# A change to a kernel

A Trainium2 kernel in raw Bass. Each change is traced through the code before it is run; then its result is given, and at the end why.

## The inputs

From the reference program:

~~~python
kernel_name = 'mk_sandwich_d2_jaxref_r4_fe0d1c'
~~~

The reference program's inputs, by name, type and shape:

~~~text
L0_attn_X: float32 [8, 512, 256]
L0_attn_Wq: float32 [512, 256]
L0_attn_Wk: float32 [512, 256]
L0_attn_Wv: float32 [512, 256]
L0_attn_Wo: float32 [256, 512]
L0_attn_lq1: float32 [16, 16]
L0_attn_lk1: float32 [16, 16]
L0_attn_lq2: float32 [16, 16]
L0_attn_lk2: float32 [16, 16]
L0_attn_rms_scale: float32 [32]
L0_ffn_wqkv: float32 [2, 256, 1536]
L0_ffn_q_scale: float32 [2, 64]
L0_ffn_k_scale: float32 [2, 64]
L0_ffn_wo: float32 [2, 512, 256]
L0_ffn_ln_g: float32 [2, 256]
L0_ffn_ln_b: float32 [2, 256]
L0_ffn_w1: float32 [2, 256, 1364]
L0_ffn_b1: float32 [2, 1364]
L0_ffn_w2: float32 [2, 682, 256]
L0_ffn_b2: float32 [2, 256]
L1_attn_Wqk_t: float32 [256, 256]
L1_attn_Wv_t: float32 [256, 256]
L1_attn_Wo_t: float32 [256, 256]
L1_attn_tau_t: float32 [16, 1, 1]
L1_attn_Wqk_c: float32 [256, 256]
L1_attn_Wv_c: float32 [256, 256]
L1_attn_Wo_c: float32 [256, 256]
L1_attn_tau_c: float32 [8, 1, 1]
L1_attn_ln1_w: float32 [256]
L1_attn_ln1_b: float32 [256]
L1_attn_ln2_w: float32 [256]
L1_attn_ln2_b: float32 [256]
L1_attn_gamma1: float32 [256]
L1_attn_gamma2: float32 [256]
L1_ffn_gate_w: float32 [256, 8]
L1_ffn_w1: float32 [8, 256, 512]
L1_ffn_b1: float32 [8, 512]
L1_ffn_ln1_g: float32 [8, 512]
L1_ffn_ln1_b: float32 [8, 512]
L1_ffn_w2: float32 [8, 512, 256]
L1_ffn_b2: float32 [8, 256]
L1_ffn_ln_g: float32 [256]
L1_ffn_ln_b: float32 [256]
~~~

## The kernel

This version passes the check below. Parts that the changes do not touch are left out, as marked.

~~~python
import concourse.bass as bass
from concourse import mybir
from contextlib import ExitStack
fp32 = mybir.dt.float32
fp32r = mybir.dt.float32r
bf16 = mybir.dt.bfloat16
ALU = mybir.AluOpType
ACT = mybir.ActivationFunctionType
AX = mybir.AxisListType
B, N, D = 8, 512, 256
P = 128
NT = N // P
# ... lines 13 to 30 left out
        self.sem = nc.alloc_semaphore(name=name)
        ctx.semaphores.append(self.sem)
        self.per_batch = per_batch
    def at(self, b, k):
        b, ahead = b if isinstance(b, tuple) else (b, 0)
        return b * self.per_batch + (ahead * self.per_batch + k)
# ... lines 37 to 52 left out
        last = nc.vector.bn_stats(stats[:, t, :], src)
    link(last, standing=passed)
    for t in range(len(srcs)):
        last = nc.vector.bn_aggr(mv[:, t, :], stats[:, t, :])
    return last
class InverseRoots:
# ... lines 59 to 70 left out
    def wait(self, eng, b, k):
        eng.wait_ge(self.ready.sem, self.ready.at(b, k + 1))
def normalise(nc, dst, src, mv, rstd, t):
    return nc.vector.tensor_scalar(dst, src, mv[:, t, 0:1], rstd[:, t:t + 1], ALU.subtract, ALU.mult)
def column(vec, p=P):
    return vec.rearrange("(n p) -> p n", p=p)
def differential_attention(nc, side, ident, x_dram, out_dram, normed_dram, wq, wk, wv, wo, lam_vecs, rms_scale, con):
# ... lines 78 to 112 left out
    sb, signal, ctx = own.sb, own.flag, own.ctx
    def run(following):
# ... lines 115 to 162 left out
        stored, normed_stored = signal("stored", 16), signal("normed_stored", 16)
# ... lines 164 to 210 left out
        def _(sp):
# ... lines 212 to 235 left out
            def store(b):
                sp.wait_ge(y_ready.sem, y_ready.at(b, 1))
                sp.dma_start(out_v[b], x_res[:, :, :]).then_inc(stored.sem, 16)
                standing_wait(sp, stored.sem, stored.at(b, 16), passed.sem)
# ... lines 240 to 585 left out
        def _(dve):
# ... lines 587 to 639 left out
            def norm_heads(b, j):
                roots_o.wait(dve, b, j)
# ... lines 642 to 663 left out
            def norm_output(b, t):
                if t == 0:
                    roots_y.wait(dve, b, 0)
                last = normalise(nc, y[:, t, :], y[:, t, :], mv_y, rstd_y, t)
# ... lines 668 to 673 left out
            def norm_last(b):
                roots_sum.wait(dve, b, 0)
                for t in range(NT):
                    last = normalise(nc, y[:, t, :], x_res[:, t, :], mv_y, rstd_y, t)
# ... lines 678 to 739 left out
            def before():
                for t in range(NT):
                    input_stats(0, t)
                roots_in.wait(dve, 0, 0)
                for t in range(NT):
                    last = normalise(nc, h[:, t, :], x_in[:, t, :], mv, rstd, t)
# ... lines 746 to 758 left out
def window_attention(nc, side, ident, x_dram, out_dram, layer, w, con):
# ... lines 760 to 783 left out
    sb, signal, ctx = own.sb, own.flag, own.ctx
# ... lines 785 to 804 left out
    def run(following):
# ... lines 806 to 830 left out
        res_loaded, stored = signal("res_loaded", 16), signal("stored", 16)
# ... lines 832 to 858 left out
        def _(sp):
# ... lines 860 to 872 left out
            def store(after):
                b = after - 1
                standing_wait(sp, y_ready.sem, y_ready.at(after, 0), passed.sem)
                sp.dma_start(out_v[b], out_sb[:, :, :]).then_inc(stored.sem, 16)
# ... lines 877 to 883 left out
            sp.sem_inc(stored.sem, 16)
# ... lines 885 to 892 left out
            sp.wait_ge(stored.sem, 16 * B)
# ... lines 894 to 1169 left out
        def _(dve):
# ... lines 1171 to 1203 left out
            def add_residual(after, half):
                b = ref(after, -1)
                dve.wait_ge(y_psum.sem, y_psum.at(b, half + 1))
                if half == 0:
                    dve.wait_ge(res_loaded.sem, res_loaded.at(b, 16))
                    dve.wait_ge(stored.sem, stored.at(after, 0))
# ... lines 1210 to 1256 left out
def gated_ffn(nc, side, ident, y_dram, x_dram, out_dram, layer, w, con, cleared=None):
# ... lines 1258 to 1264 left out
    sb, signal, ctx = own.sb, own.flag, own.ctx
# ... lines 1266 to 1268 left out
    out_sb, yn = sb("out", [P, NT, D]), sb("yn", [P, NT, D])
# ... lines 1270 to 1282 left out
    loaded, stored = signal("loaded", 3 * 16), signal("stored", 16)
# ... lines 1284 to 1300 left out
    for lo, n, at in ((0, 0, 0), (HID, 1, G_AT)):
# ... lines 1302 to 1338 left out
    def norm_input(dve, b):
        roots_in.wait(dve, b, 0)
        for t in range(NT):
            last = normalise(nc, hn[:, t, :], shifted[:, t, :], mv, rstd, t)
# ... lines 1343 to 1347 left out
    def run(following):
# ... lines 1349 to 1354 left out
        def _(sp):
            def store(b):
# ... lines 1357 to 1360 left out
                sp.dma_start(out_v[b], out_sb[:, :, :]).then_inc(stored.sem, 16)
                sp.wait_ge(stored.sem, stored.at(b, 16))
# ... lines 1363 to 1391 left out
        def _(pool):
            def norm_output(b):
                roots.step(pool, b, 0, rstd_y[:, :], mv_y[:, :, 1], EPS, neg_half[:, :])
                pool.wait_ge(roots.ready.sem, roots.ready.at(b, 1))
                if b >= 1:
                    pool.wait_ge(stored.sem, stored.at(b - 1, 16))
                for t in range(NT):
                    last = nc.gpsimd.tensor_scalar(out_sb[:, t, :], yn[:, t, :], mv_y[:, t, 0:1], rstd_y[:, t:t + 1],
# ... lines 1400 to 1491 left out
        def _(dve):
            dve.wait_ge(weights_in.sem, 16 * len(loads))
            def output_stats(b):
                row_stats(nc, Order(dve, out_order, b), [yn[:, t, :] for t in range(NT)], stats_y, mv_y,
# ... lines 1496 to 1504 left out
            def add_output(b):
                dve.wait_ge(y_psum.sem, y_psum.at(b, 1))
                dve.wait_ge(biased.sem, biased.at(b, 1))
                if LAST:
                    if b >= 1:
                        dve.wait_ge(normed.sem, normed.at(b - 1, 1))
                    nc.vector.tensor_tensor(yn[:, :, :], y_res[:, :, :], ps_y[:, :, :], ALU.add).then_inc(y_taken.sem, 1)
                    dve.wait_ge(y_taken.sem, y_taken.at(b, 1))
                else:
                    if b >= 1:
                        dve.wait_ge(stored.sem, stored.at(b - 1, 16))
# ... lines 1516 to 1536 left out
            def norm_last(b):
                roots.wait(dve, b, 0)
                out = following.handed
                for t in range(NT):
                    last = normalise(nc, out[:, t, :], yn[:, t, :], mv_y, rstd_y, t)
# ... lines 1542 to 1551 left out
def diffusion_attention(nc, side, ident, x_dram, out_dram, w, con):
# ... lines 1553 to 1614 left out
    sb, signal, ctx = own.sb, own.flag, own.ctx
# ... lines 1616 to 1712 left out
        last = nc.vector.bn_stats(stats_in[:, t, :], x_in[:, t, :])
# ... lines 1714 to 1733 left out
    def run(following):
# ... lines 1735 to 1764 left out
        res_loaded, stored = signal("res_loaded", 16), signal("stored", 16)
# ... lines 1766 to 1801 left out
        def _(sp):
# ... lines 1803 to 1818 left out
            def store(b):
                standing_wait(sp, y_ready.sem, y_ready.at(b, 1), passed.sem)
                sp.dma_start(out_v[b], x_res[:, :, :]).then_inc(stored.sem, 16)
                standing_wait(sp, stored.sem, stored.at(b, 16), passed.sem)
# ... lines 1823 to 2273 left out
        def _(dve):
# ... lines 2275 to 2350 left out
            def norm_between(b, prior):
                roots.wait(dve, b, 0)
                if prior:
                    dve.wait_ge(hT2_psum.sem, hT2_psum.at(ref(b, -1), KD))
                for t in range(NT):
                    last = normalise(nc, hn2[:, t, :], h[:, t, :], mv, rstd, t)
# ... lines 2357 to 2453 left out
            def norm_last(b):
                roots.wait(dve, b, 1)
                for t in range(NT):
                    last = normalise(nc, y[:, t, :], h[:, t, :], mv, rstd, t)
# ... lines 2458 to 2469 left out
def expert_mixture(nc, side, ident, x_dram, out_dram, sorted_dram, mixed_dram, w, con):
# ... lines 2471 to 2479 left out
    sb, signal, ctx = own.sb, own.flag, own.ctx
# ... lines 2481 to 2541 left out
    def norm_input(dve, b):
        roots_in.wait(dve, b - EARLY, 0)
        for t in range(NT):
            last = normalise(nc, h[b][:, t, 1:D + 1], x[b][:, t, :], mv_in, rstd_in, t)
# ... lines 2546 to 2560 left out
        last = nc.vector.bn_stats(early_stats[:, t, :], lent_x[c % 2][:, t, :])
# ... lines 2562 to 2569 left out
    def early_norm(dve, c, half):
        if half == 0:
# ... lines 2572 to 2574 left out
            early_roots.wait(dve, c, 0)
            nc.vector.tensor_copy(lent_h[c][:, :, 0], goals[:, tiles(c)])
        for t in (2 * half, 2 * half + 1):
            last = normalise(nc, lent_h[c][:, t, 1:D + 1], lent_x[c % 2][:, t, :], early_mv[:, c, :, :],
# ... lines 2579 to 2658 left out
        if first == 0:
            pool.wait_ge(early_placed.sem, early_placed.at(c, 1))
        for n in range(first, last):
            nc.gpsimd.indirect_dma_start(sorted_dram[:, :], bass.IndirectOffsetOnAxis(ap=place[:, c, n:n + 1], axis=0),
                                         lent_h[c][:, n % NT, :], None).then_inc(early_sorted.sem, 16)
    def early_landed(sp):
        sp.wait_ge(early_sorted.sem, early_sorted.at(EARLY, 0))
    def run(following):
        for b in range(B):
            if b != EARLY:
                x[b], h[b] = x[b] or sb(f"x{b}", [P, NT, D]), sb(f"h{b}", [P, NT, D + 2])
        LATE = B - EARLY
        hT = sb("hT", [P, 2, KD, N])
        logits, best = sb("logits", [P, NT, E]), sb("best", [P, NT, 8])
        index = sb("index", [P, NT, 8], mybir.dt.uint32)
        index_f = sb("index_f", [P, 2, NT])
        picks, chosen = sb("picks", [P, B, 2, NT, E]), sb("chosen", [P, 2, NT, E])
        slots, picked = sb("slots", [P, NT, E]), sb("picked", [P, 2, NT, E])
        place_f = sb("place_f", [P, B, 2 * NT])
        total = sb("total", [P, E])
        over, blocks = sb("over", [P, E, TILES]), sb("blocks", [P, E])
        summed, ends = sb("summed", [P, E, E]), sb("ends", [P, E])
        done = sb("done", [P, BLOCKS, E])
        expert_f, behind = sb("expert_f", [P, BLOCKS]), sb("behind", [1, BLOCKS])
        row_f = sb("row_f", [1, BLOCKS])
        plan_f, plan = sb("plan_f", [1, 2, BLOCKS]), sb("plan", [1, 2, BLOCKS], mybir.dt.int32)
        rows = sb("rows", [P, HOLD, D + 2])
        goal_f, goal = sb("goal_f", [P, 2 * HOLD]), sb("goal", [P, 2 * HOLD], mybir.dt.uint32)
        rT = sb("rT", [P, 2, KD, P])
        w1 = sb("w1", [P, HOLD, KD * H])
        w2 = sb("w2", [P, HOLD, KH * D + 2 * KH])
        b1, b2 = sb("b1", [P, E * H]), sb("b2", [P, E * D])
        z, zn = sb("z", [P, 2, H]), sb("zn", [P, 2, H])
        gT = sb("gT", [P, 2, KH, P])
        y = sb("y", [P, HOLD, D])
        stats, mv, rstd = sb("stats", [P, 2, 6]), sb("mv", [P, 2, 2]), sb("rstd", [P, 2, 1])
        got = sb("got", [P, 3, NT, 2, D])
        yn, last_norm = sb("yn", [P, 2, NT, D]), sb("last_norm", [P, 2, NT, D])
        ln_g, ln_b = sb("ln_g", [P, D]), sb("ln_b", [P, D])
        stats_out, mv_out, rstd_out = (sb("stats_out", [P, 2, NT, 6]), sb("mv_out", [P, NT, 2]), sb("rstd_out", [P, NT]))
        mv_sum, rstd_sum = sb("mv_sum", [P, 2, NT, 2]), sb("rstd_sum", [P, 2, NT])
        neg_mean, shift = sb("neg_mean", [P, NT]), sb("shift", [P, NT])
        ps_z, ps_t, ps_h, ps_y = ([ctx.enter_context(nc.psum_tensor(f"d_ps_{name}{i}", [P, H], fp32)) for i in range(2)]
                                  for name in "zthy")
        biases_in = signal("biases_in")
        x_again, h_again = signal("x_again", 16), signal("h_again")
        hT_psum, hT_ready = signal("hT_psum", KD), signal("hT_ready", KD)
        gates_psum, gates_read = signal("gates_psum"), signal("gates_read")
        select_order, counted = signal("select_order", 4), signal("counted", NT)
        pair_ready, exp_ready = signal("pair_ready"), signal("exp_ready")
        rank_psum, rank_read = signal("rank_psum"), signal("rank_read")
        slot_order, place_ready = signal("slot_order", 6), signal("place_ready")
        total_psum, plan_order, plan_ready = signal("total_psum"), signal("plan_order"), signal("plan_ready")
        numbered, paired = signal("numbered"), signal("paired")
        sorted_in = signal("sorted_in", 2 * NT * 16)
        rows_in, w1_in, w2_in, y_stored = ([signal(f"{name}{i}", 16) for i in range(HOLD)]
                                           for name in ("rows_in", "w1_in", "w2_in", "y_stored"))
        rT_psum, rT_ready = signal("rT_psum"), signal("rT_ready")
        z_psum, z_read, z_linked = signal("z_psum"), signal("z_read"), signal("z_linked")
        roots = InverseRoots(ctx, nc, "d_roots", 1)
        zn_ready, znT_psum, g_ready = signal("zn_ready"), signal("znT_psum"), signal("g_ready")
        y_psum, y_ready = signal("y_psum"), signal("y_ready")
        goal_added, goal_ready = signal("goal_added"), signal("goal_ready")
        got_in, weighted, sum_psum = [signal(f"got_in{i}", 16) for i in range(3)], signal("weighted", 2), signal("sum_psum")
        first_half, first_added = signal("first_half", 16), signal("first_added", 2)
        sum_linked, out_linked, scaled_once, out_scaled = signal("sum_linked"), signal("out_linked"), signal("scaled_once"), signal("out_scaled")
        roots_sum, roots_out = InverseRoots(ctx, nc, "d_roots_sum", 1), InverseRoots(ctx, nc, "d_roots_out", 1)
        mean_taken, shifted, out_normed, out_ready = (signal("mean_taken"), signal("shifted"), signal("out_normed"),
                                                      signal("out_ready"))
        stored = [signal(f"stored{i}", 16) for i in range(2)]
        sums = lambda b, t: h[0][:, t, 1:D + 1] if b == 0 else (ps_z, ps_t, ps_h, ps_y)[b % 4][t // 2][:, t % 2 * D:(t % 2 + 1) * D]
        biases = [(b1[:, :], w["b1"].rearrange("e h -> (e h)").partition_broadcast(P)),
                  (b2[:, :], w["b2"].rearrange("e d -> (e d)").partition_broadcast(P)),
                  (ln_g[:, :], w["ln_g"].partition_broadcast(P)), (ln_b[:, :], w["ln_b"].partition_broadcast(P))]
        block = ctx.enter_context(nc.Block())
        @block.sync
        def _(sp):
            for b in range(EARLY + 1, B - 1):
                sp.wait_ge(x_loaded.sem, x_loaded.at(b - 1 - EARLY, 16))
                sp.dma_start(x[b][:, :, :], x_v[b]).then_inc(x_loaded.sem, 16)
            for dst, src in biases:
                sp.dma_start(dst, src).then_inc(biases_in.sem, 16)
            def load_first(j):
                if j >= HOLD:
                    sp.wait_ge(z_psum.sem, z_psum.at(j - HOLD, 1))
                e = sp.value_load(plan[0:1, 0, j:j + 1], min_val=0, max_val=E - 1)
                sp.dma_start(w1[:, j % HOLD, :], w["first"][bass.ds(e, 1), :, :].rearrange("e p n -> (e p) n"))\
                  .then_inc(w1_in[j % HOLD].sem, 16)
            def load_rows(j):
                if j >= HOLD:
                    sp.wait_ge(goal_added.sem, goal_added.at(j - HOLD, 1))
                row = sp.value_load(plan[0:1, 1, j:j + 1], min_val=0, max_val=SPARE)
                sp.dma_start(rows[:, j % HOLD, :], sorted_dram[bass.ds(row, P), :]).then_inc(rows_in[j % HOLD].sem, 16)
            def load_second(j):
                if j >= HOLD:
                    sp.wait_ge(y_psum.sem, y_psum.at(j - HOLD, 1))
                e = sp.value_load(plan[0:1, 0, j:j + 1], min_val=0, max_val=E - 1)
                sp.dma_start(w2[:, j % HOLD, :], w["second"][bass.ds(e, 1), :, :].rearrange("e p n -> (e p) n"))\
                  .then_inc(w2_in[j % HOLD].sem, 16)
            def load_again(b):
                if b:
                    sp.wait_ge(x_again.sem, x_again.at(b, 0))
                sp.dma_start(x[b][:, :, :], x_v[b]).then_inc(x_again.sem, 16)
            sp.wait_ge(plan_ready.sem, 1)
            for j in range(HOLD):
                load_first(j)
            sp.wait_ge(sorted_in.sem, sorted_in.at(LATE, 0))
            for s in range(BLOCKS + 2):
                if HOLD <= s < BLOCKS:
                    load_first(s)
                if s < BLOCKS:
                    load_rows(s)
                if 0 <= s - 2 < BLOCKS:
                    load_second(s - 2)
                if s % 16 == 8 and s // 16 < EARLY:
                    load_again(s // 16)
            def load_results(b):
                if b == 3:
                    sp.wait_ge(first_added.sem, 2)
                elif b > 3:
                    sp.wait_ge(sum_psum.sem, sum_psum.at(b - 4, 1))
                elif b == 1:
                    sp.wait_ge(got_in[0].sem, got_in[0].at(1, 0))
                lo = HOLD * P + 2 * b * N
                results = mixed_dram[lo:lo + 2 * N, :].rearrange("(t p k) d -> p t k d", p=P, k=2)
                parts = slice(0, NT // 2) if b == 0 else slice(0, NT)
                sp.dma_start(got[:, b % 3, parts, :, :], results[:, parts, :, :]).then_inc(got_in[b % 3].sem, 16)
            for i in range(HOLD):
                sp.wait_ge(y_stored[i].sem, y_stored[i].at((BLOCKS - 1 - i) // HOLD, 16))
            for b in range(B):
                load_results(b)
            for i in range(2):
                sp.wait_ge(stored[i].sem, stored[i].at(B // 2, 0))
        @block.gpsimd
        def _(pool):
            def scatter(b):
                pool.wait_ge(place_ready.sem, place_ready.at(b - EARLY, 1))
                for n in range(2 * NT):
                    nc.gpsimd.indirect_dma_start(
                        sorted_dram[:, :], bass.IndirectOffsetOnAxis(ap=place[:, b, n:n + 1], axis=0),
                        h[b][:, n % NT, :], None).then_inc(sorted_in.sem, 16)
            def find_goals(j):
                if j == 0:
                    pool.wait_ge(plan_ready.sem, 1)
                pool.wait_ge(rows_in[j % HOLD].sem, rows_in[j % HOLD].at(j // HOLD, 16))
                to = slice(j % GOALS, j % GOALS + 1)
                nc.gpsimd.tensor_scalar(goal_f[:, to], rows[:, j % HOLD, D + 1:D + 2], expert_f[:, j:j + 1],
                                        rows[:, j % HOLD, 0:1], ALU.is_equal, ALU.add).then_inc(goal_added.sem, 1)
                pool.wait_ge(goal_added.sem, goal_added.at(j, 1))
                if j >= GOALS:
                    pool.wait_ge(y_stored[j % HOLD].sem, y_stored[j % HOLD].at(j // HOLD - 1, 0))
                at = TILES + j % HOLD
                nc.gpsimd.tensor_scalar(goal[:, to], goal_f[:, to], goals[:, at:at + 1], None, ALU.max)\
                  .then_inc(goal_ready.sem, 1)
            def send(j):
                pool.wait_ge(y_ready.sem, y_ready.at(j, 1))
                pool.wait_ge(goal_ready.sem, goal_ready.at(j, 1))
                if j >= HOLD:
                    pool.wait_ge(y_stored[j % HOLD].sem, y_stored[j % HOLD].at(j // HOLD, 0))
                nc.gpsimd.indirect_dma_start(
                    mixed_dram[:, :], bass.IndirectOffsetOnAxis(ap=goal[:, j % GOALS:j % GOALS + 1], axis=0),
                    y[:, j % HOLD, :], None).then_inc(y_stored[j % HOLD].sem, 16)
            pool.wait_ge(numbered.sem, 1)
            for s in range(LATE + 2):
                if 0 < s < LATE:
                    roots_in.step(pool, s, 0, rstd_in[:, :], mv_in[:, :, 1], EPS, neg_half[:, :])
                if s >= 2:
                    scatter(EARLY + s - 2)
            for j in range(2):
                find_goals(j)
            for s in range(BLOCKS + 3):
                if s < BLOCKS:
                    roots.step(pool, s, 0, rstd[:, s % 2, :], mv[:, s % 2, 1:2], EPS, neg_half[:, 0:1])
                if 0 <= s - 3:
                    send(s - 3)
                if s + 2 < BLOCKS:
                    find_goals(s + 2)
            nc.gpsimd.drain()
            def root_of_sum(b):
                roots_sum.step(pool, b, 0, rstd_sum[:, b % 2, :], mv_sum[:, b % 2, :, 1], EPS, neg_half[:, :])
            def root_of_output(b):
# ... lines 2840 to 2845 stand in the diff
                nc.gpsimd.tensor_tensor(shift[:, :], neg_mean[:, :], rstd_out[:, :], ALU.mult).then_inc(shifted.sem, 1)
            def add_input(b):
                pool.wait_ge(out_normed.sem, out_normed.at(b, 1))
                nc.gpsimd.tensor_tensor(last_norm[:, b % 2, :, :], last_norm[:, b % 2, :, :], x[b][:, :, :], ALU.add)\
                  .then_inc(out_ready.sem, 1)
            for s in range(B + 2):
                if s < B:
# ... lines 2853 to 2859 stand in the diff
            pe.wait_ge(gates_in.sem, 16 * len(gates))
            def turn_input(b):
                n = b - EARLY
                pe.wait_ge(h_ready.sem, h_ready.at(n, 1))
                for k in range(KD):
                    if n >= 2:
                        pe.wait_ge(hT_ready.sem, hT_ready.at(n - 2, k + 1))
                    for t in range(NT):
                        last = nc.tensor.transpose((ps_z, ps_t)[b % 2][k][:, t * P:(t + 1) * P],
                                                   h[b][:, t, 1 + k * P:1 + (k + 1) * P], ident[:, :])
                    last.then_inc(hT_psum.sem, 1)
            def weigh_gates(b):
                n = b - EARLY
                pe.wait_ge(hT_ready.sem, hT_ready.at(n, KD))
                if n >= 2:
                    pe.wait_ge(gates_read.sem, gates_read.at(n - 2, 1))
                for t in range(NT):
                    for k in range(KD):
                        last = nc.tensor.matmul(ps_y[b % 2][:, t * E:(t + 1) * E], hT[:, b % 2, k, t * P:(t + 1) * P],
                                                gate_w[:, k, :], start=k == 0, stop=k == KD - 1)
                last.then_inc(gates_psum.sem, 1)
            def rank(b):
                n = b - EARLY
                pe.wait_ge(counted.sem, counted.at(n, NT))
                if n >= 2:
                    pe.wait_ge(rank_read.sem, rank_read.at(n - 2, 1))
                nc.tensor.matmul(ps_h[b % 2][:, 0:NT * E], before_me[:, :],
                                 chosen[:, b % 2, :, :].rearrange("p t e -> p (t e)"), start=True, stop=False)
                nc.tensor.matmul(ps_h[b % 2][:, 0:NT * E], ones[:, :],
                                 counts[:, tiles(b), :].rearrange("p t e -> p (t e)"), start=False, stop=True)\
                  .then_inc(rank_psum.sem, 1)
            for s in range(EARLY, B + 1):
                if s < B:
                    turn_input(s)
                    weigh_gates(s)
                if s > EARLY:
                    rank(s - 1)
            nc.tensor.matmul(ps_t[0][:, 0:E], ones[:, :], counts[:, TILES, :], start=True, stop=True)\
              .then_inc(total_psum.sem, 1)
            def turn_rows(j):
                pe.wait_ge(rows_in[j % HOLD].sem, rows_in[j % HOLD].at(j // HOLD, 16))
                if j >= 2:
                    pe.wait_ge(rT_ready.sem, rT_ready.at(j - 2, 1))
                else:
                    pe.wait_ge(rank_read.sem, rank_read.at(LATE - 1, 1))
                for k in range(KD):
                    last = nc.tensor.transpose(ps_h[j % 2][:, k * P:(k + 1) * P], rows[:, j % HOLD, 1 + k * P:1 + (k + 1) * P],
                                               ident[:, :])
                last.then_inc(rT_psum.sem, 1)
            def hidden(j):
                pe.wait_ge(w1_in[j % HOLD].sem, w1_in[j % HOLD].at(j // HOLD, 16))
                pe.wait_ge(rT_ready.sem, rT_ready.at(j, 1))
                if j >= 2:
                    pe.wait_ge(z_read.sem, z_read.at(j - 2, 1))
                for k in range(KD):
                    last = nc.tensor.matmul(ps_z[j % 2][:, :], rT[:, j % 2, k, :], w1[:, j % HOLD, k * H:(k + 1) * H],
                                            start=k == 0, stop=k == KD - 1)
                last.then_inc(z_psum.sem, 1)
            def turn_hidden(j):
                pe.wait_ge(zn_ready.sem, zn_ready.at(j, 1))
                if j >= 2:
                    pe.wait_ge(g_ready.sem, g_ready.at(j - 2, 1))
# ... lines 2922 to 2951 left out
                    pe.wait_ge(h_again.sem, h_again.at(b, 1))
                for k in range(-1, 2):
                    if k >= 0:
                        pe.wait_ge(weighted.sem, weighted.at(b - 1, k + 1))
                    for t in range(NT):
                        last = nc.tensor.matmul(sums(b, t), ident[:, :], h[b][:, t, 1:D + 1] if k < 0 else got[:, b % 3, t, k, :],
                                                start=k < 0 and t % 2 == 0, stop=k == 1 and t % 2 == 1)
                last.then_inc(sum_psum.sem, 1)
            for b in range(1, B):
                sum_results(b)
        @block.scalar
        def _(act):
            def evacuate_hT(b):
                n = b - EARLY
                if n >= 2:
                    act.wait_ge(gates_psum.sem, gates_psum.at(n - 2, 1))
                for k in range(KD):
                    act.wait_ge(hT_psum.sem, hT_psum.at(n, k + 1))
                    nc.scalar.copy(hT[:, b % 2, k, :], (ps_z, ps_t)[b % 2][k][:, :]).then_inc(hT_ready.sem, 1)
            def weigh_pair(b):
                act.wait_ge(pair_ready.sem, pair_ready.at(b - EARLY, 1))
                nc.scalar.activation(pair[:, b, 1, :], pair[:, b, 1, :], ACT.Exp).then_inc(exp_ready.sem, 1)
            for s in range(EARLY, B + 1):
                if s < B:
                    evacuate_hT(s)
                if s > EARLY:
                    weigh_pair(s - 1)
            def evacuate_rows(j):
                act.wait_ge(rT_psum.sem, rT_psum.at(j, 1))
                if j >= 2:
                    act.wait_ge(z_psum.sem, z_psum.at(j - 2, 1))
                nc.scalar.copy(rT[:, j % 2, :, :].rearrange("p k n -> p (k n)"), ps_h[j % 2][:, 0:KD * P])\
                  .then_inc(rT_ready.sem, 1)
            def activate(j):
                act.wait_ge(w2_in[j % HOLD].sem, w2_in[j % HOLD].at(j // HOLD, 16))
                act.wait_ge(znT_psum.sem, znT_psum.at(j, 1))
                if j >= 2:
                    act.wait_ge(y_psum.sem, y_psum.at(j - 2, 1))
                for c in range(KH):
                    gain, bias = (w2[:, j % HOLD, KH * D + n * KH + c:KH * D + n * KH + c + 1] for n in range(2))
                    last = nc.scalar.activation(gT[:, j % 2, c, :], ps_t[j % 2][:, c * P:(c + 1) * P], ACT.Gelu,
                                                bias=bias, scale=gain)
                last.then_inc(g_ready.sem, 1)
            evacuate_rows(0)
            for s in range(BLOCKS + 2):
                if s + 1 < BLOCKS:
                    evacuate_rows(s + 1)
                if 0 <= s - 2 < BLOCKS:
                    activate(s - 2)
            def weigh(b, k):
                act.wait_ge(got_in[b % 3].sem, got_in[b % 3].at(b // 3 + 1, 0))
                for t in range(NT):
                    last = nc.scalar.activation(got[:, b % 3, t, k, :], got[:, b % 3, t, k, :], ACT.Identity,
                                                scale=pair[:, b, k, t:t + 1])
                last.then_inc(weighted.sem, 1)
            def norm_output(b):
                act.wait_ge(shifted.sem, shifted.at(b, 1))
                act.wait_ge(out_scaled.sem, out_scaled.at(b, 1))
                if b >= 2:
                    act.wait_ge(stored[b % 2].sem, stored[b % 2].at(b // 2, 0))
                for t in range(NT):
                    last = nc.scalar.activation(last_norm[:, b % 2, t, :], yn[:, b % 2, t, :], ACT.Identity,
                                                bias=shift[:, t:t + 1], scale=rstd_out[:, t:t + 1])
                last.then_inc(out_normed.sem, 1)
            def store(b):
                act.wait_ge(out_ready.sem, out_ready.at(b, 1))
                act.dma_start(out_v[b], last_norm[:, b % 2, :, :]).then_inc(stored[b % 2].sem, 16)
            for i in range(HOLD):
                act.wait_ge(y_stored[i].sem, y_stored[i].at((BLOCKS - 1 - i) // HOLD, 16))
            act.dma_start(got[:, 0, NT // 2:NT, :, :],
                          mixed_dram[HOLD * P:HOLD * P + 2 * N, :].rearrange("(t p k) d -> p t k d", p=P, k=2)[:, NT // 2:NT, :, :])\
               .then_inc(first_half.sem, 16)
            act.wait_ge(paired.sem, paired.at(LATE, 0))
            for s in range(B + 4):
# ... lines 3026 to 3032 stand in the diff
        @block.vector
        def _(dve):
            dve.wait_ge(gates_in.sem, 16 * len(gates))
            def select(b):
                n = b - EARLY
                link = Order(dve, select_order, n)
                dve.wait_ge(gates_psum.sem, gates_psum.at(n, 1))
                nc.vector.tensor_copy(logits[:, :, :].rearrange("p t e -> p (t e)"), ps_y[b % 2][:, 0:NT * E])\
                  .then_inc(gates_read.sem, 1)
                dve.wait_ge(gates_read.sem, gates_read.at(n, 1))
                for t in range(NT):
                    last = nc.vector.max(best[:, t, :], logits[:, t, :])
                link(last)
                for t in range(NT):
                    last = nc.vector.max_index(index[:, t, :], best[:, t, :], logits[:, t, :])
                nc.vector.tensor_tensor(pair[:, b, 1, :], best[:, :, 1], best[:, :, 0], ALU.subtract)\
                  .then_inc(pair_ready.sem, 1)
                link(last)
                link(nc.vector.tensor_copy(index_f[:, :, :].rearrange("p k t -> p t k"), index[:, :, 0:2]))
                nc.vector.tensor_copy(h[b][:, :, D + 1], index_f[:, 1, :])
                for k in range(2):
                    last = nc.vector.tensor_tensor(picks[:, b, k, :, :], iota[:, :].unsqueeze(1).to_broadcast([P, NT, E]),
                                                   index_f[:, k, :].unsqueeze(2).to_broadcast([P, NT, E]), ALU.is_equal)
                link(last)
                if n >= 2:
                    dve.wait_ge(rank_psum.sem, rank_psum.at(n - 2, 1))
                nc.vector.tensor_tensor(chosen[:, b % 2, :, :], picks[:, b, 0, :, :], picks[:, b, 1, :, :], ALU.max)\
                  .then_inc(slot_order.sem, 1)
                dve.wait_ge(slot_order.sem, slot_order.at(n, 1))
                for t in range(NT):
                    nc.vector.tensor_tensor(counts[:, b * NT + t + 1, :], counts[:, b * NT + t, :], chosen[:, b % 2, t, :],
                                            ALU.add).then_inc(counted.sem, 1)
                    dve.wait_ge(counted.sem, counted.at(n, t + 1))
                link.close()
            def find_places(b):
                n = b - EARLY
                dve.wait_ge(rank_psum.sem, rank_psum.at(n, 1))
                nc.vector.tensor_tensor(slots[:, :, :], ps_h[b % 2][:, 0:NT * E].rearrange("p (t e) -> p t e", e=E),
                                        regions[:, :].unsqueeze(1).to_broadcast([P, NT, E]), ALU.add)\
                  .then_inc(rank_read.sem, 1)
                dve.wait_ge(exp_ready.sem, exp_ready.at(n, 1))
                nc.vector.tensor_scalar(pair[:, b, 0, :], pair[:, b, 1, :], 1.0, None, ALU.add).then_inc(slot_order.sem, 1)
                dve.wait_ge(rank_read.sem, rank_read.at(n, 1))
                for k in range(2):
                    last = nc.vector.tensor_tensor(picked[:, k, :, :], picks[:, b, k, :, :], slots[:, :, :], ALU.mult)
                last.then_inc(slot_order.sem, 1)
                dve.wait_ge(slot_order.sem, slot_order.at(n, 3))
                nc.vector.reciprocal(pair[:, b, 0, :], pair[:, b, 0, :]).then_inc(slot_order.sem, 1)
                nc.vector.tensor_reduce(place_f[:, b, :], picked[:, :, :, :].rearrange("p k t e -> p (k t) e"), AX.X, ALU.add)\
                  .then_inc(slot_order.sem, 1)
                dve.wait_ge(slot_order.sem, slot_order.at(n, 5))
                nc.vector.tensor_copy(place[:, b, :], place_f[:, b, :]).then_inc(place_ready.sem, 1)
                nc.vector.tensor_tensor(pair[:, b, 1, :], pair[:, b, 1, :], pair[:, b, 0, :], ALU.mult)\
                  .then_inc(paired.sem, 1)
                dve.sem_inc(slot_order.sem, 1)
                dve.wait_ge(paired.sem, paired.at(n, 1))
            for b in range(EARLY, B):
                last = nc.vector.tensor_copy(h[b][:, :, 0], goals[:, tiles(b)])
            last.then_inc(numbered.sem, 1)
            for s in range(EARLY, B + 2):
                if EARLY < s < B:
                    input_stats(dve, s)
# ... lines 3095 to 3137 left out
            def normalise_hidden(j):
                roots.wait(dve, j, 0)
# ... lines 3140 to 3146 left out
                dve.wait_ge(y_psum.sem, y_psum.at(j, 1))
                if j >= HOLD:
                    dve.wait_ge(y_stored[j % HOLD].sem, y_stored[j % HOLD].at(j // HOLD, 0))
                nc.vector.tensor_tensor(y[:, j % HOLD, :], ps_y[j % 2][:, 0:D], b2[:, bass.ds(e * D, D)], ALU.add)\
                  .then_inc(y_ready.sem, 1)
            def norm_again(b, t):
                if t == 0:
                    dve.wait_ge(x_again.sem, x_again.at(b, 16))
                last = normalise(nc, h[b][:, t, 1:D + 1], x[b][:, t, :], early_mv[:, b, :, :], early_rstd[:, b, :], t)
                if t == NT - 1:
                    last.then_inc(h_again.sem, 1)
            for s in range(BLOCKS + 4):
                if s < BLOCKS:
                    take_hidden(s)
                if 0 <= s - 1 < BLOCKS:
                    normalise_hidden(s - 1)
                if 0 <= s - 3 < BLOCKS:
                    take_output(s - 3)
                if 0 <= s // 16 - 1 < EARLY and s % 16 < NT:
                    norm_again(s // 16 - 1, s % 16)
            def add_first():
                dve.wait_ge(got_in[0].sem, got_in[0].at(0, 16))
                for k in range(2):
                    for t in range(NT):
                        if k == 0 and t == NT // 2:
                            dve.wait_ge(first_half.sem, 16)
                        last = nc.vector.scalar_tensor_tensor(h[0][:, t, 1:D + 1], got[:, 0, t, k, :], pair[:, 0, k, t:t + 1],
                                                              h[0][:, t, 1:D + 1], ALU.mult, ALU.add)
                    last.then_inc(first_added.sem, 1)
                    dve.wait_ge(first_added.sem, k + 1)
            def sum_stats(b):
                if b:
                    dve.wait_ge(sum_psum.sem, sum_psum.at(b - 1, 1))
                if b >= 1:
                    dve.wait_ge(roots_sum.ready.sem, roots_sum.ready.at(b - 1, 1))
                for t in range(NT):
                    last = nc.vector.bn_stats(stats_out[:, 0, t, :], sums(b, t))
                last.then_inc(sum_linked.sem, 1)
                dve.wait_ge(sum_linked.sem, sum_linked.at(b, 1))
                for t in range(NT):
                    last = nc.vector.bn_aggr(mv_sum[:, b % 2, t, :], stats_out[:, 0, t, :])
                last.then_inc(roots_sum.given.sem, 1)
            def scale_output(b):
                roots_sum.wait(dve, b, 0)
                if b >= 2:
                    dve.wait_ge(out_normed.sem, out_normed.at(b - 2, 1))
                for t in range(NT):
                    last = nc.vector.scalar_tensor_tensor(yn[:, b % 2, t, :], sums(b, t), mv_sum[:, b % 2, t, 0:1], ln_g[:, :],
                                                          ALU.subtract, ALU.mult)
                last.then_inc(scaled_once.sem, 1)
                dve.wait_ge(scaled_once.sem, scaled_once.at(b, 1))
                for t in range(NT):
                    last = nc.vector.scalar_tensor_tensor(yn[:, b % 2, t, :], yn[:, b % 2, t, :], rstd_sum[:, b % 2, t:t + 1],
                                                          ln_b[:, :], ALU.mult, ALU.add)
                last.then_inc(out_scaled.sem, 1)
                dve.wait_ge(out_scaled.sem, out_scaled.at(b, 1))
            def output_stats(b):
                for t in range(NT):
                    last = nc.vector.bn_stats(stats_out[:, 1, t, :], yn[:, b % 2, t, :])
                last.then_inc(out_linked.sem, 1)
                dve.wait_ge(out_linked.sem, out_linked.at(b, 1))
                if b >= 1:
                    dve.wait_ge(shifted.sem, shifted.at(b - 1, 1))
# ... lines 3210 to 3215 stand in the diff
                    sum_stats(s)
# ... lines 3217 to 3222 stand in the diff
    own.lend, own.early_load, own.early_statistics, own.early_root, own.early_norm = (lend, early_load, early_statistics,
                                                                                      early_root, early_norm)
    own.early_turn, own.early_copy, own.early_weigh, own.early_select = early_turn, early_copy, early_weigh, early_select
    own.early_exponential, own.early_rank, own.early_places = early_exponential, early_rank, early_places
    own.early_scatter, own.early_landed = early_scatter, early_landed
    own.early_copied, own.early_read, own.early_rank_read = early_copied, early_read, early_rank_read
    return own
def build(nc, a, con, out):
    under = lambda prefix: {n[len(prefix):]: x for n, x in a.items() if n.startswith(prefix)}
    first, ffn, second, experts = under("L0_attn_"), under("L0_ffn_"), under("L1_attn_"), under("L1_ffn_")
    x1, x2, x3 = (nc.dram_tensor(f"x{n}_dram", (B, N, D), fp32).ap() for n in (1, 2, 3))
    y = [nc.dram_tensor(f"y{n}_dram", (B, N, D), fp32).ap() for n in range(3)]
    h1 = nc.dram_tensor("h1_dram", (B, N, D), fp32).ap()
    rows = nc.dram_tensor("rows_dram", (8 * B * N + P, D + 2), fp32).ap()
    mixed = nc.dram_tensor("mixed_dram", (4 * P + 2 * B * N, D), fp32).ap()
    lam_vecs = [first[n] for n in ("lq1", "lk1", "lq2", "lk2")]
    with ExitStack() as ctx:
        ident = ctx.enter_context(nc.sbuf_tensor("ident", [P, P], fp32, side="left"))
        stages = (
            lambda side: differential_attention(nc, side, ident, first["X"], x1, h1, first["Wq"], first["Wk"], first["Wv"],
                                                first["Wo"], lam_vecs, first["rms_scale"], con),
            lambda side: window_attention(nc, side, ident, h1, y[0], 0, ffn, con),
            lambda side: gated_ffn(nc, side, ident, y[0], x1, y[1], 0, ffn, con, rows),
            lambda side: window_attention(nc, side, ident, y[1], y[2], 1, ffn, con),
            lambda side: gated_ffn(nc, side, ident, y[2], x1, x2, 1, ffn, con),
            lambda side: diffusion_attention(nc, side, ident, x2, x3, second, con),
            lambda side: expert_mixture(nc, side, ident, x3, out, rows, mixed, experts, con))
        following = stages[0]("left")
        for n in range(len(stages)):
            now, following = following, stages[n + 1](("right", "left")[n % 2]) if n + 1 < len(stages) else None
            now.run(following)
def mask_constants(np, bf):
    low = -1e30
    q, k = np.arange(128)[:, None], np.arange(128)[None, :]
    con = {"ident": np.eye(128, dtype=np.float32), "ident_h": np.eye(128, dtype=bf)}
    con["causal_wide"] = np.where(k > q, low, 0.0).astype(np.float32)
    con["map_mask"] = (np.arange(128)[:, None] % 32 // 16 == np.arange(2)[None, :]).astype(np.float32)
    row, head = np.arange(128) % 32, np.arange(128) // 32
    low_half, low_of_eight = row >= 16, row % 8 >= 4
    con["rows"] = np.stack([2.0 * low_half - 1, low_half, 2.0 * low_of_eight - 1, low_of_eight], 1).astype(np.float32)
    same = head[:, None] == head[None, :]
    col = np.arange(16)
    con["neg_norm"] = np.stack([np.where((col // 8 == j) & (col % 4 == head[:, None]) & (row < 16)[:, None], -1.0, 0.0)
                                for j in range(2)], 1).astype(np.float32)
    con["block_mask"] = np.where(same, 0.0, low).astype(np.float32)
    before, own = np.where(k < q, low, 0.0), np.where(k > q, low, 0.0)
    first = np.concatenate([np.full_like(before, low), own], 1)
    rest = np.concatenate([before, own], 1)
    con["window_mask"] = np.stack([first, rest, rest], 1).astype(bf)
    half = np.arange(0, 64, 2, dtype=np.float32)
    inv_freq = np.float32(1.0) / np.float32(10000.0) ** (half / np.float32(64))
    t = np.arange(512, dtype=np.float32)
    freqs = (t[:, None] * inv_freq[None, :]).astype(np.float64)
    base = (half + np.float32(0.4 * 64)) / np.float32(1.4 * 64)
    scale = base.astype(np.float64)[None, :] ** ((t - 256) / 64.0)[:, None]
    cos, sin = np.cos(freqs), np.sin(freqs)
    both = lambda x: np.concatenate([x, x], 1)
    signed = lambda x: np.concatenate([-x, x], 1)
    con["cos"] = np.stack([both(8 * cos * scale), both(cos / scale)]).astype(np.float32)
    con["sin"] = np.stack([signed(8 * sin * scale), signed(sin / scale)]).astype(np.float32)
    con["iota"] = np.tile(np.arange(8, dtype=np.float32), (128, 1))
    con["regions"] = np.tile(np.arange(8, dtype=np.float32) * 4096, (128, 1))
# ... lines 3285 to 3320 left out
~~~

## The check

Each version is built for the chip and then run in the instruction-level simulator with its race detector on. The run must end, and the outputs must be finite and agree with the reference within bounds. A version can fail by a data race, a semaphore race, a deadlock, NaN or inf, wrong values, a read of memory that it has not written, or a refusal by the build. The simulator fills memory that was never written with NaN and refuses most reads of bytes that still belong to an earlier tile.

## Change 1, to the kernel above

~~~diff
--- before.py
+++ after.py
@@ -2840,6 +2840,8 @@
                 if b >= 1:
                     pool.wait_ge(out_normed.sem, out_normed.at(b - 1, 1))
                 roots_out.step(pool, b, 0, rstd_out[:, :], mv_out[:, :, 1], EPS, neg_half[:, :])
+                if b == B - 1:
+                    return
                 nc.gpsimd.tensor_scalar(neg_mean[:, :], mv_out[:, :, 0], -1.0, None, ALU.mult).then_inc(mean_taken.sem, 1)
                 pool.wait_ge(mean_taken.sem, mean_taken.at(b, 1))
                 pool.wait_ge(roots_out.ready.sem, roots_out.ready.at(b, 1))
@@ -2853,7 +2855,7 @@
                     root_of_sum(s)
                 if 0 <= s - 1 < B:
                     root_of_output(s - 1)
-                if s >= 2:
+                if 0 <= s - 2 < B - 1:
                     add_input(s - 2)
         @block.tensor
         def _(pe):
@@ -3026,7 +3028,7 @@
                 if 0 < s < B:
                     weigh(s, 0)
                     weigh(s, 1)
-                if 0 <= s - 3 < B:
+                if 0 <= s - 3 < B - 1:
                     norm_output(s - 3)
                 if s >= 4:
                     store(s - 4)
@@ -3210,6 +3212,15 @@
                 for t in range(NT):
                     last = nc.vector.bn_aggr(mv_out[:, t, :], stats_out[:, 1, t, :])
                 last.then_inc(roots_out.given.sem, 1)
+            def finish_last(b):
+                roots_out.wait(dve, b, 0)
+                dve.wait_ge(stored[b % 2].sem, stored[b % 2].at(b // 2, 0))
+                for t in range(NT):
+                    last = normalise(nc, last_norm[:, b % 2, t, :], yn[:, b % 2, t, :], mv_out, rstd_out, t)
+                last.then_inc(out_normed.sem, 1)
+                dve.wait_ge(out_normed.sem, out_normed.at(b, 1))
+                nc.vector.tensor_tensor(last_norm[:, b % 2, :, :], last_norm[:, b % 2, :, :], x[b][:, :, :], ALU.add)\
+                  .then_inc(out_ready.sem, 1)
             add_first()
             for s in range(B + 1):
                 if s < B:
@@ -3217,6 +3228,7 @@
                 if s >= 1:
                     scale_output(s - 1)
                     output_stats(s - 1)
+            finish_last(B - 1)
         own.close()
     own.ahead_sync, own.ahead_load, own.ahead_fill, own.ahead_root, own.run = ahead_sync, ahead_load, ahead_fill, ahead_root, run
     own.ahead_stats, own.ahead_norm = (lambda dve: input_stats(dve, EARLY)), (lambda dve: norm_input(dve, EARLY))
~~~

### Trace

1. Hunks in order.
 - Hunk 1, pool `root_of_output(b)`: at b = 7 it returns after `roots_out.step`. This drops the batch-7 `neg_mean` and `shift` writes and the batch-7 increments of `mean_taken` and `shifted`.
 - Hunk 2, pool loop: `add_input` runs for b = 0..6 instead of 0..7, so Pool makes 7 increments of `out_ready`.
 - Hunk 3, act loop: `norm_output` runs for b = 0..6, so ACT makes 7 increments of `out_normed`. `store(s - 4)` is unchanged, b = 0..7.
 - Hunk 4, dve: new `finish_last(b)` touches `last_norm[:, 1]`, `yn[:, 1]`, `mv_out`, `rstd_out`, `x[7]`, `stored[1]`, `out_normed` and `out_ready`.
 - Hunk 5, dve: `finish_last(B - 1)` is called after the loop.

2. Dropped increments: does any wait still expect `shifted` = 8 or `mean_taken` = 8? `output_stats(b)` waits `shifted.at(b - 1, 1)`, at most `at(6, 1)` = 7, which Pool reaches in `root_of_output(6)`. `norm_output(b)` waits `shifted.at(b, 1)`, at most 7 now. The `mean_taken` wait at b = 7 stands behind the return. None is left hanging among the printed lines. The body of `own.close()` is left out.

3. Does the batch-7 chain finish at all? DVE at s = 8 runs `scale_output(7)` and `output_stats(7)`, which increments `roots_out.given`. Pool at s = 8 runs `root_of_output(7)`: it waits `out_normed.at(6, 1)` = 7, met by ACT's `norm_output(6)` at its s = 9, which needs `shifted` 7 and `out_scaled` 7. For its slot, that call also waits `stored[0]` at(3, 0) = 48, the stores of batches 0, 2 and 4. The last of those, `store(4)`, is at ACT's s = 8, earlier on that queue. Then `roots_out.step` raises `ready`, and DVE passes `roots_out.wait(dve, 7, 0)`. It next waits `stored[1]` at(3, 0) = 48: stores 1, 3 and 5. `store(5)` is at ACT's s = 9 and needs `out_ready` 6, from `add_input(5)` at Pool's s = 7. No cycle appears.

4. New data accesses on DVE.
 - `yn[:, 1]` was written by `scale_output(7)`, and DVE waited `out_scaled.at(7, 1)`; its data is complete.
 - `mv_out` was written by the DVE's own `bn_aggr`. The Pool root waited on `given` and DVE waits on `ready`, so the read follows the landed write; `rstd_out` is covered by the same `ready`.
 - `last_norm[:, 1]` held batch 5: ACT wrote it, Pool added, and `store(5)` read it. The wait for 48 on `stored[1]` covers all three, as 48 is the full count of three DMAs of 16.
 - `x[7]`: its loading lines are left out, but the stage's `input_stats(dve, 7)` is a DVE user of it earlier in the same queue. Nothing printed overwrites it afterwards; `load_again` touches b < EARLY.
 - The read of `last_norm[:, 1]` after the four `normalise` calls is behind `dve.wait_ge(out_normed.sem, out_normed.at(b, 1))`, which is 8. That also meets the Trainium skill's warning in "VectorE: DVE Perf Modes" that a same-engine read after write needs a semaphore.
 - Operands are fp32 in SBUF, with `[P, 1]` scalars; legal for VectorE. The shapes `[P, NT, D]` agree.

5. `out_normed` now has two incrementing engines. Can DVE's increment stand in for one of ACT's? ACT takes the value to 7. DVE increments only after `roots_out` ready for batch 7, and Pool made that ready after waiting `out_normed` >= 7. All seven ACT increments therefore precede the DVE one. Pool's later wait in `add_input(6)` asks for 7, already seen on the same queue. DVE's wait for 8 can be met only by the complete set. This semaphore is sound.

6. `out_ready` also has two incrementing engines. Does the same argument hold? Pool's loop at s = 8 does, in code order:
 - `root_of_output(7)`: wait `out_normed` 7, `roots_out.step(..., 7, ...)`, return;
 - `add_input(6)`: wait `out_normed` 7, add on `last_norm[:, 0]`, `.then_inc(out_ready.sem, 1)`, which should be the seventh increment.

 The `ready` signal that releases DVE is raised before `add_input(6)` is issued. Its increment is therefore not in the past of anything learned through `roots_out.ready`.

7. Do the remaining waits of `finish_last(7)` bring `add_input(6)` in? `stored[1]` = 48 covers `store(5)`, which waited `out_ready.at(5, 1)` = 6, only `add_input(0..5)`. `out_normed` = 8 counts ACT's 0..6 and the DVE's own. `norm_output(6)` precedes `add_input(6)` and says nothing of its completion. No DVE wait names `stored[0]` for batch 6 or `out_ready` 7. Pool's `add_input(6)` and DVE's last `tensor_tensor` are unordered.

8. The consequence on ACT at s = 10: `store(6)` does `act.wait_ge(out_ready.sem, out_ready.at(6, 1))`, value 7. With six Pool increments done, the seventh may be Pool's for batch 6 or DVE's for batch 7. If DVE's comes first, `store(6)` sends `last_norm[:, 0]` while Pool's add of `x[6]` is still under way. ACT has no other wait on that add. In the earlier form all eight increments came from one Pool queue in batch order; that property is gone. DVE has four normalisations plus an add to run after the root, and Pool has one large add, so timing may often favour the right order, but no semaphore enforces it.

9. Other waits on the pair: `store(7)` asks 8 and needs both increments, so it is sound. The final SP waits, `stored[i].at(4, 0)` = 64, are met by four stores per slot, as before.

10. Weighing. Data dependencies of the new DVE work close, there is no deadlock, and arithmetic is the same normalisation written as subtract and multiply. The fault is the shared `out_ready`: the wait for 7 in `store(6)` can be met by either engine's increment. The missing order holds on every schedule, so a detector based on ordering should report it even if the values come out right. The DRAM/SBUF race on `last_norm[:, 0]` is only its follow-on, if DVE happens to be first. The forecast is a semaphore race.

Verdict before the run: it fails with a semaphore race (chance of passing: 5 in 100).

### Result

The version failed with a semaphore race.

~~~text
SemaphoreRace: DVE (I-40205) increments semaphore 211:d_out_ready from 7 to 8 and is not ordered after Activation (I-36536)'s wait for it >= 7, which can be met by Pool (I-33946) (incremented it to 7) and also by this update: on hardware the wait may pass after either.
~~~

## Trying a fix

Steps 6 to 8 found it: DVE's final add in `finish_last(7)` raises `d_out_ready` from 7 to 8, unordered against Pool's seventh increment and Activation's wait for 7 in `store(6)`. DVE must first see Pool's 7; waiting just before that add leaves the normalisations free.

~~~diff
--- before.py
+++ after.py
@@ -3220,4 +3220,5 @@
                 last.then_inc(out_normed.sem, 1)
                 dve.wait_ge(out_normed.sem, out_normed.at(b, 1))
+                dve.wait_ge(out_ready.sem, out_ready.at(b, 0))
                 nc.vector.tensor_tensor(last_norm[:, b % 2, :, :], last_norm[:, b % 2, :, :], x[b][:, :, :], ALU.add)\
                   .then_inc(out_ready.sem, 1)
~~~

For b = 7, `out_ready.at(b, 0)` is 7, and only Pool's adds for batches 0 to 6 can supply it, so DVE's increment follows every increment that `store(6)` counts. `add_input(6)` needs only Activation's seventh `out_normed`, so no cycle arises. The counts stay 8 for `out_ready` and 64 for each `stored`. What remains is a second fault hidden behind the first, perhaps in left-out lines such as the body of `own.close()`; that looks unlikely. Chance of passing: 92 in 100.

The patched version passed the check.

The pass confirms that the added wait closes the reported race and brings in no deadlock; the patched version was not run on a chip. It cures the fault, giving up the overlap of DVE's last add with `add_input(6)`. The forecast's "needs only Activation's seventh `out_normed`" is too narrow: Pool's `root_of_output(7)` stands first, fed by DVE's `output_stats(7)`. That precedes `finish_last(7)`, so there is still no cycle. The `own.close()` remark guesses at left-out lines.

## Why change 1 failed

An increment that a wait for at least a count did not count is safe if ordered after that wait, or after the increments the wait counted. The rule comes from the checker, and the message applies it. Before the change all eight increments came from Pool's one queue in batch order, so 7 meant batch 6.

By the code a chip could be harmed too: an early DVE increment lets `store(6)` send `last_norm[:, 0]` before Pool has finished adding `x[6]`. That outcome was not run.

The trace in hindsight. The verdict before the run was right. Steps 6 to 8 decided it, finding that nothing orders Pool's `add_input(6)` against DVE's final increment. The counts recompute: seven Pool increments, `stored[1]` 48, `store(6)` at ACT's s = 10.

Step 6 overstates one order: "raised before `add_input(6)` is issued". With the early return, no printed line makes Pool wait for `ready` before `add_input(6)`. The finding needs only that `ready` does not follow that add.

Step 5 calls `out_normed` "sound". The patched version bears that out: it still has two engines incrementing this semaphore, and it passed. DVE's increment there follows ACT's seven through Pool's wait for 7.

Step 4 on `x[7]` and step 3 on the root rest partly on left-out lines.

To carry over. When the last trip of a loop is moved to another engine but keeps incrementing the old semaphore, check each wait for a lower count: the new increment must be ordered after that wait or after the increments it counts, or it needs its own semaphore.
